# A change to a kernel

A Trainium2 kernel in raw Bass. Each change is traced through the code before it is run; then its result is given, and at the end why.

## The kernel

This version passes the check below. Parts that the changes do not touch are left out, as marked.

~~~python
from contextlib import ExitStack
import concourse.bass as bass
from concourse import mybir
F32 = mybir.dt.float32
BF16 = mybir.dt.bfloat16
F16 = mybir.dt.float16
I32 = mybir.dt.int32
U32 = mybir.dt.uint32
ALU = mybir.AluOpType
ACT = mybir.ActivationFunctionType
AX = mybir.AxisListType
P = 128
MASKED = -1.0e30
EPS = 1e-5
DROP = 4096
def decoder_layer(nc, x, ctx_in, w_qk, w_v, slope, wk, w_xv, bv, wq, bq, wo, bo,
                  gate_w, gate_b, expert_bias, w1, b1, w2, b2, out):
    B, S, D = x.shape
    SK = ctx_in.shape[1]
    E, _, F = w1.shape
    DC = D // P
    KC = 3
    SP_ = SK // KC
    FC = F // P
    FH = F // 2
    N = B * S
    TILES = -(-N // P)
    SLOTS = TILES + E - 1
    COLS = SLOTS + 2
    WE = 2 * DC * F
    BR = F + D
    SCALE = float(D) ** -0.5
    assert S <= P and SP_ * KC == SK and SP_ <= P and DC == 2 and FC * D == DC * F
    with ExitStack() as stack:
        def sb(name, shape, dt=F32):
            return stack.enter_context(nc.sbuf_tensor(name, shape, dt))
        def sem(name):
            return stack.enter_context(nc.semaphore(name))
        x2_rows = nc.dram_tensor("x2_rows", [N, D], F32, kind="Internal").ap()
        bias_parts = nc.dram_tensor("bias_parts", [3, E, BR], BF16, kind="Internal").ap()
        w_ex = sb("w_ex", [P, E * WE])
        bias_rows = sb("bias_rows", [P, E * BR], BF16)
        ident = sb("ident", [P, P])
        ones = sb("ones", [P, P])
# ... lines 45 to 49 left out
        wqk_s = sb("wqk_s", [P, DC, D])
        wvT = sb("wvT", [P, DC, D])
        a_x = sb("a_x", [P, DC, D])
        m_x = sb("m_x", [P, DC, D])
        c_x = sb("c_x", [P, DC])
        b_x = sb("b_x", [S, D])
        gwT = sb("gwT", [P, DC, E])
        gb = sb("gb", [S, E])
        shared = sb("shared", [P, 4480])
        raw = shared[:, 0:5 * DC * D].rearrange("p (n c d) -> p n c d", n=5, c=DC)
        raw_wv, raw_wo, raw_wq, raw_wk, raw_xv = (raw[:, n] for n in range(5))
        woT = shared[:, 2560:3072].rearrange("p (c d) -> p c d", c=DC)
        bst = shared[0:E, 3072:3072 + BR]
        gw_raw = sb("gw_raw", [E, D])
        gb_raw = sb("gb_raw", [S, 2, E])
        bq_col = sb("bq_col", [P, DC])
        bv_col = sb("bv_col", [P, DC])
        bv_wide = sb("bv_wide", [P, DC, S])
        bo_row = sb("bo_row", [1, D])
        slope_c = sb("slope_c", [S, 1])
        xw = [sb(f"xw{u}", [S, D]) for u in range(2)]
# ... lines 71 to 73 left out
        y1 = sb("y1", [S, D])
        x1 = sb("x1", [S, D])
        x1b = [sb(f"x1b{u}", [S, D]) for u in range(2)]
        x2 = sb("x2", [S, D])
        x2T = sb("x2T", [P, DC, S])
        cw_own = sb("cw_own", [SP_, KC, D])
        late = [(E - 1) * WE]
        def borrow(rows, *shape):
            n = shape[0] * (shape[1] if len(shape) == 2 else 1)
            v = w_ex[0:rows, late[0]:late[0] + n]
            late[0] += n
            assert late[0] <= E * WE
            return v.rearrange("p (a b) -> p a b", b=shape[1]) if len(shape) == 2 else v
        cw = [cw_own, borrow(SP_, KC, D)]
        xT = borrow(P, DC, S)
        gT = borrow(P, DC, S)
        uT = borrow(P, DC, S)
        x1T = borrow(P, DC, S)
# ... lines 92 to 97 left out
        st = sb("st", [P, 64])
        logit = sb("logit", [S, B, E])
        rt = sb("rt", [S, 2200])
        bpart = rt[0:E, 0:3 * BR // 2].bitcast(BF16).rearrange("p (n f) -> p n f", n=3)
# ... lines 102 to 119 left out
        bank = [stack.enter_context(nc.psum_tensor(f"bank{n}", [P, 512], F32)) for n in range(8)]
        def cols2(b, n=S):
            return bank[b][:, 0:DC * n].rearrange("p (c n) -> p c n", c=DC)
        names = """x_in0 x_in1 ctx_in0 ctx_in1 wqk_in wv_in weights_in small_in experts_in ident_ready ones_ready
            alibi_flat alibi_ready wide_ready tables_ready
            wvT_psum wvT_ready woT_psum woT_ready gwT_psum gwT_ready a_psum a_ready m_psum m_ready c_psum
            c_ready bx_psum bx_ready bias_split bias_stored bias_in bias_zeroed
# ... lines 127 to 133 left out
            hT0_psum hT1_psum hT0_ready hT1_ready y3_psum y3_ready y3_bn y3_agg y3_stats y3_rstd o_ready
            scattered0 scattered1 passed""".split()
        s = {n: sem(n) for n in names}
        x_in = [s["x_in0"], s["x_in1"]]
        c_in = [s["ctx_in0"], s["ctx_in1"]]
        gathered = [s["gathered0"], s["gathered1"]]
        scattered = [s["scattered0"], s["scattered1"]]
        idx_ready = [s["idx_ready0"], s["idx_ready1"]]
        oidx_ready = [s["oidx_ready0"], s["oidx_ready1"]]
        def wait(e, name, n):
            if not (isinstance(n, int) and n <= 0):
                e.wait_ge(s[name], n)
        def waited(e):
            e.sem_inc(s["passed"], 1)
        class Step:
            def __init__(self, t, u):
                self.t, self.u = t, u
                self.n = 2 * t + u
                self.a, self.b, self.c, self.d, self.g = (self.batch(k) for k in range(5))
            def batch(self, k):
                n = self.n - k
                return n if not isinstance(n, int) or 0 <= n < B else None
            def half(self, k):
                side = (self.u - k) % 2
                return side, self.t + (self.u - k - side) // 2
        STAGES = 5
        FULL = -(-(STAGES - 1) // 2)
        def run_steps(e, step, between=None):
            for n in range(2 * FULL):
                if between:
                    between(n)
                step(Step(n // 2, n % 2))
            with e.Fori(FULL, B // 2) as t:
                for u in range(2):
                    step(Step(t, u))
            for n in range(B, B + STAGES - 1):
                step(Step(n // 2, n % 2))
        block = stack.enter_context(nc.Block())
        @block.sync
        def _(sp):
            def load_x(k, step):
                side, before = step.half(k)
                if not (isinstance(before, int) and before == 0):
                    sp.wait_ge(s["y1_ready"], step.n - k - 1)
                sp.dma_start(xw[side][:, :], x[bass.ds(step.n - k, 1), :, :].rearrange("o s d -> (o s) d")).then_inc(x_in[side], 16)
            def load_ctx(k, step):
                side, before = step.half(k)
                if not (isinstance(before, int) and before == 0):
                    sp.wait_ge(s["ccT_psum"], step.n - k - 1)
                sp.dma_start(cw[side].rearrange("p c d -> p (c d)") if side else cw[side][:, :, :].rearrange("p c d -> p (c d)"),
                             ctx_in[bass.ds(step.n - k, 1), :, :].rearrange("o (p c) d -> (o p) (c d)", c=KC)).then_inc(c_in[side], 16)
            def load_weight(dst, src, name):
                sp.dma_start(dst, src.rearrange("(c p) e -> p c e", p=P)).then_inc(s[name], 16)
            def step(p):
                if p.g is not None:
                    sp.wait_ge(s["x2_ready"], p.g + 1)
                    sp.dma_start(x2_rows[bass.ds(p.g * S, S), :], x2[:, :]).then_inc(s["x2_stored"], 16)
                if p.batch(1) is not None and not (isinstance(p.n, int) and p.n < 3):
                    load_ctx(1, p)
                if p.batch(-1) is not None and not (isinstance(p.n, int) and p.n < 1):
                    load_x(-1, p)
            sp.sem_inc(s["x2_stored"], 16)
            load_x(0, Step(0, 0))
            load_weight(wqk_s[:, :, :], w_qk, "wqk_in")
            load_weight(raw_wv, w_v, "wv_in")
            load_x(0, Step(0, 1))
            for dst, src in ((raw_wo, wo), (raw_wq, wq), (raw_wk, wk), (raw_xv, w_xv)):
                load_weight(dst, src, "weights_in")
            load_ctx(0, Step(0, 0))
            load_ctx(0, Step(0, 1))
            for n in range(2 * FULL):
                step(Step(n // 2, n % 2))
            with sp.Fori(FULL, B // 2 - 1) as t:
                for u in range(2):
                    step(Step(t, u))
            for n in range(B - 2, B + STAGES - 1):
                step(Step(n // 2, n % 2))
        @block.gpsimd
        def _(pool):
            pool.memset(ident[:, :], 0.0).then_inc(s["ident_ready"], 1)
            pool.wait_ge(s["ident_ready"], 1)
            pool.affine_select(out=ident[:, :], in_=ident[:, :], compare_op=ALU.not_equal, fill=1.0, base=0,
                               pattern=[[-1, P]], channel_multiplier=1).then_inc(s["ident_ready"], 1)
            def rstd(n, k, rows):
                pool.wait_ge(s[f"y{n}_stats"], k + 1)
                pool.tensor_tensor(st[0:rows, 8 * n + 2:8 * n + 3], st[0:rows, 8 * n + 2:8 * n + 3], st[0:rows, 40:41],
                                   ALU.pow).then_inc(s[f"y{n}_rstd"], 1)
            def add_bias(p):
                side, before = p.half(2)
                pool.wait_ge(s["x1_ready"], p.c + 1)
                if not (isinstance(before, int) and before == 0):
                    pool.wait_ge(s["y2_ready"], p.c - 1)
                pool.wait_ge(s["bx_ready"], 1)
                pool.tensor_tensor(x1b[side][:, :], x1[:, :], b_x[:, :], ALU.add).then_inc(s["x1b_ready"], 1)
            pool.iota(iota_i[:, 0:P], pattern=[[1, P]], base=0, channel_multiplier=-1).then_inc(s["ones_ready"], 1)
            pool.iota(iota_i[:, P:2 * P], pattern=[[1, P]], base=0, channel_multiplier=0).then_inc(s["ones_ready"], 1)
            pool.iota(iota_i[:, 2 * P:2 * P + B], pattern=[[S, B]], base=0, channel_multiplier=1).then_inc(s["ones_ready"], 1)
            pool.memset(st[:, 40:41], -0.5).then_inc(s["ones_ready"], 1)
            pool.memset(ones[:, :], 1.0).then_inc(s["ones_ready"], 1)
            pool.memset(ones3[:, :], 0.0).then_inc(s["ident_ready"], 1)
            pool.memset(ones16[:, :], 1.0).then_inc(s["ones_ready"], 1)
            pool.wait_ge(s["ident_ready"], 3)
            pool.memset(ones3[0:3, :], 1.0).then_inc(s["ones_ready"], 1)
            pool.wait_ge(s["ones_ready"], 7)
            pool.affine_select(out=low16[:, :], in_=ones16[:, :], compare_op=ALU.is_gt, fill=0.0, base=0,
                               pattern=[[1, P]], channel_multiplier=-1).then_inc(s["ones_ready"], 1)
            pool.wait_ge(s["alibi_flat"], 1)
            pool.affine_select(out=alibi[:, :], in_=alibi[:, :], compare_op=ALU.is_ge, fill=MASKED, base=0,
                               pattern=[[-1, S]], channel_multiplier=1).then_inc(s["alibi_ready"], 1)
            pool.memset(bias_rows[:, :].bitcast(F32), 0.0).then_inc(s["bias_zeroed"], 1)
            pool.wait_ge(s["bias_split"], 1)
            pool.dma_start(bias_parts.rearrange("n e f -> e n f"), bpart[:, :, :]).then_inc(s["bias_stored"], 16)
            pool.wait_ge(s["bias_stored"], 16)
            pool.wait_ge(s["bias_zeroed"], 1)
            pool.dma_start(bias_rows[0:3, :], bias_parts.rearrange("n e f -> n (e f)")).then_inc(s["bias_in"], 16)
            def step(p):
                if p.c is not None:
                    rstd(1, p.c, S)
                if p.g is not None:
                    rstd(2, p.g, S)
                if p.c is not None:
                    add_bias(p)
            run_steps(pool, step)
            last_row = pool.to_reg(N - 1)
            def gather(u, k):
                pool.wait_ge(idx_ready[u], k + 1)
                waited(pool)
                pool.indirect_dma_start(xg[u], None, x2_rows, bass.IndirectOffsetOnAxis(ap=idx_in[u][:, :].bitcast(U32), axis=0),
                                        bounds_check=last_row, oob_is_err=False).then_inc(gathered[u], 16)
            def keep(u, k):
                pool.wait_ge(gathered[u], 16 * (k + 1))
                pool.wait_ge(s["y3_ready"], 2 * k + u + 1)
                waited(pool)
                pool.tensor_scalar(x_keep, xg[u], 1.0, 0.0, ALU.mult, ALU.add).then_inc(s["kept"], 1)
                pool.wait_ge(s["xgT_psum"], 2 * k + u + 1)
            pool.wait_ge(s["x2_stored"], 16 * (B + 1))
# ... lines 270 to 273 left out
            with pool.Fori(0, SLOTS // 2) as t:
                for u in range(2):
                    with pool.If(2 * t + u < used):
# ... lines 277 to 281 left out
                        pool.wait_ge(oidx_ready[u], t + 1)
                        waited(pool)
                        pool.indirect_dma_start(out.rearrange("b s d -> (b s) d"),
                                                bass.IndirectOffsetOnAxis(ap=idx_out[u][:, :].bitcast(U32), axis=0),
# ... lines 286 to 291 left out
        def _(act):
            def load_expert(e):
                act.dma_start(w_ex[:, bass.ds(e * WE, WE // 2)].rearrange("p (c f) -> p c f", c=DC),
                              w1[bass.ds(e, 1), :, :].rearrange("o (c p) f -> p (o c) f", p=P)).then_inc(s["experts_in"], 16)
                act.dma_start(w_ex[:, bass.ds(e * WE + WE // 2, WE // 2)].rearrange("p (c d) -> p c d", c=FC),
                              w2[bass.ds(e, 1), :, :].rearrange("o (c p) d -> p (o c) d", p=P)).then_inc(s["experts_in"], 16)
            def copy(dst, src, scale=1.0):
                return act.activation(dst, src, ACT.Copy, scale=scale)
            def step(p):
                if not isinstance(p.n, int) or 1 <= p.n < B:
                    load_expert(p.n - 1)
                if p.b is not None:
                    act.wait_ge(s["pT_psum"], p.b + 1)
                    copy(pT[:, :], bank[1][0:S, 0:S]).then_inc(s["pT_ready"], 1)
                if p.d is not None:
                    act.wait_ge(s["pcT_psum"], p.d + 1)
                    copy(pcT[:, :, :], bank[2][0:SP_, 0:KC * S].rearrange("p (c n) -> p c n", c=KC)).then_inc(s["pcT_ready"], 1)
                if p.b is not None:
                    act.wait_ge(s["uT_psum"], p.b + 1)
                    copy(uT[:, :, :], cols2(4)).then_inc(s["uT_ready"], 1)
                if p.a is not None:
                    act.wait_ge(s["xT_psum"], p.a + 1)
                    copy(xT[:, :, :], cols2(0)).then_inc(s["xT_ready"], 1)
                if p.d is not None:
                    act.wait_ge(s["ccT_psum"], p.d + 1)
                    copy(ccT[:, :, :], cols2(1)).then_inc(s["ccT_ready"], 1)
                if p.c is not None:
                    act.wait_ge(s["x1T_psum"], p.c + 1)
                    copy(x1T[:, :, :], cols2(3)).then_inc(s["x1T_ready"], 1)
                if p.a is not None:
                    act.wait_ge(s["gT_psum"], p.a + 1)
                    copy(gT[:, :, :], cols2(0), SCALE).then_inc(s["gT_ready"], 1)
                if p.g is not None:
                    act.wait_ge(s["x2T_psum"], p.g + 1)
                    copy(x2T[:, :, :], cols2(7)).then_inc(s["x2T_ready"], 1)
                if p.c is not None:
                    act.wait_ge(s["cT_psum"], p.c + 1)
                    copy(cT[:, 0, :], bank[5][:, 0:SK]).then_inc(s["cT_ready"], 1)
                    act.wait_ge(s["rT_psum"], p.c + 1)
                    act.wait_ge(s["c_ready"], 1)
                    for d in range(DC):
                        act.activation(rT[:, d, :], cols2(2)[:, d, :], ACT.Identity, bias=c_x[:, d:d + 1]).then_inc(s["rT_ready"], 1)
                if p.a is not None:
                    act.wait_ge(s["sc_max"], p.a + 1)
                    act.activation(pr[:, :], sc[:, :], ACT.Exp, bias=st[0:S, 0:1], accum_out=st[0:S, 1:2]).then_inc(s["p_ready"], 1)
                if p.c is not None:
                    act.wait_ge(s["sc2_max"], p.c + 1)
                    act.activation(pc[:, :], bank[5][0:S, 0:SK], ACT.Exp, bias=st[0:S, 2:3], accum_out=st[0:S, 3:4]).then_inc(s["pc_ready"], 1)
            def between(n):
                if n != 1:
                    return
                act.wait_ge(s["wvT_psum"], 1)
                copy(wvT[:, :, :], bank[4][:, :].rearrange("p (c d) -> p c d", c=DC)).then_inc(s["wvT_ready"], 1)
                act.wait_ge(s["woT_psum"], 1)
                copy(woT, bank[5][:, :].rearrange("p (c d) -> p c d", c=DC)).then_inc(s["woT_ready"], 1)
                act.wait_ge(s["a_psum"], 1)
                copy(a_x[:, :, :], bank[6][:, :].rearrange("p (c d) -> p c d", c=DC), SCALE).then_inc(s["a_ready"], 1)
                act.wait_ge(s["gwT_psum"], 1)
                copy(gwT[:, :, :], bank[2][:, 0:DC * E].rearrange("p (c d) -> p c d", c=DC)).then_inc(s["gwT_ready"], 1)
                act.wait_ge(s["m_psum"], 1)
                copy(m_x[:, :, :], bank[7][:, :].rearrange("p (c d) -> p c d", c=DC)).then_inc(s["m_ready"], 1)
                act.wait_ge(s["c_psum"], 1)
                copy(c_x[:, :], bank[5][:, 0:DC], SCALE).then_inc(s["c_ready"], 1)
                act.wait_ge(s["bx_psum"], 1)
                copy(b_x[:, :], bank[6][0:S, 0:D]).then_inc(s["bx_ready"], 1)
            for dst, src in ((gw_raw[:, :], gate_w), (bst[:, 0:F], b1), (bst[:, F:BR], b2),
                             (gb_raw[:, 0, :], gate_b.partition_broadcast(S)),
                             (gb_raw[:, 1, :], expert_bias.partition_broadcast(S)),
                             (slope_c[:, :], slope.partition_broadcast(S)),
                             (bo_row[:, :], bo.rearrange("(o d) -> o d", o=1)),
                             (bq_col[:, :], bq.rearrange("(c p) -> p c", p=P)),
                             (bv_col[:, :], bv.rearrange("(c p) -> p c", p=P))):
                act.dma_start(dst, src, allow_slow_non_contiguous=True).then_inc(s["small_in"], 16)
            run_steps(act, step, between)
            act.wait_ge(s["out2_psum"], B)
            act.wait_ge(s["x2_ready"], B)
            load_expert(E - 1)
            def xg_evacuated(n):
                act.wait_ge(s["xgT_psum"], n + 1)
                copy(xgT, cols2(6, P)).then_inc(s["xgT_ready"], 1)
            xg_evacuated(0)
            act.wait_ge(s["used_ready"], 1)
            used = act.value_load(slots_used[0:1, 0:1], min_val=TILES, max_val=SLOTS)
            with act.Fori(0, SLOTS // 2) as t:
                for u in range(2):
                    n = 2 * t + u
                    with act.If(n < used):
# ... lines 379 to 383 left out
                        act.wait_ge(s["hT1_psum"], n + 1)
                        copy(hidT[:, FC // 2:FC, :], bank[3][:, :].rearrange("p (c n) -> p c n", c=FC // 2)).then_inc(s["hT1_ready"], 1)
        @block.vector
        def _(dve):
            done = [0]
            def link(ins):
                done[0] += 1
                ins.then_inc(s["route"], 1)
                dve.wait_ge(s["route"], done[0])
            dve.wait_ge(s["ones_ready"], 8)
            dve.wait_ge(s["small_in"], 16 * 9)
            dve.tensor_copy(num[:, :], iota_i[0:S, P:2 * P])
            dve.tensor_copy(num16[:, :], iota_i[0:S, P:2 * P])
            link(dve.tensor_copy(sc[:, :], iota_i[0:S, 0:S]))
            dve.tensor_scalar(alibi[:, :], sc[:, :], slope_c[:, 0:1], None, ALU.mult).then_inc(s["alibi_flat"], 1)
            dve.tensor_tensor(gb[:, :], gb_raw[:, 0, :], gb_raw[:, 1, :], ALU.add).then_inc(s["logit_ready"], 1)
            dve.tensor_copy(bv_wide[:, :, :], bv_col[:, :].unsqueeze(2).to_broadcast([P, DC, S])).then_inc(s["wide_ready"], 1)
            def ln_mean(n, y, rows, k):
                part = st[0:rows, 38 + 6 * n:44 + 6 * n]
                dve.wait_ge(s[f"y{n}_ready"], k + 1 + (n == 3))
                dve.bn_stats(part, y).then_inc(s[f"y{n}_bn"], 1)
            def ln_merge(n, rows, k):
                part = st[0:rows, 38 + 6 * n:44 + 6 * n]
                dve.wait_ge(s[f"y{n}_bn"], k + 1)
                waited(dve)
                dve.bn_aggr(st[0:rows, 8 * n + 1:8 * n + 3], part).then_inc(s[f"y{n}_agg"], 1)
            def ln_var(n, rows, k):
                dve.wait_ge(s[f"y{n}_agg"], k + 1)
                dve.tensor_scalar(st[0:rows, 8 * n + 2:8 * n + 3], st[0:rows, 8 * n + 2:8 * n + 3], EPS, None,
                                  ALU.add).then_inc(s[f"y{n}_stats"], 1)
            def ln_apply(n, dst, y, rows, k):
                dve.wait_ge(s[f"y{n}_rstd"], k + 1)
                return dve.tensor_scalar(dst, y, st[0:rows, 8 * n + 1:8 * n + 2], st[0:rows, 8 * n + 2:8 * n + 3],
                                         ALU.subtract, ALU.mult)
            def step(p):
                if p.b is not None:
                    dve.wait_ge(s["p_ready"], p.b + 1)
                    dve.reciprocal(st[0:S, 4:5], st[0:S, 1:2]).then_inc(s["p_inv"], 1)
                if p.d is not None:
                    dve.wait_ge(s["pc_ready"], p.d + 1)
                    dve.reciprocal(st[0:S, 5:6], st[0:S, 3:4]).then_inc(s["pc_inv"], 1)
                if p.c is not None:
                    if not (isinstance(p.c, int) and p.c == 0):
                        dve.wait_ge(s["x1b_ready"], p.c)
                    ln_apply(1, x1[:, :], y1[:, :], S, p.c).then_inc(s["x1_ready"], 1)
                if p.g is not None:
                    dve.wait_ge(s["x2_stored"], 16 * p.g + 16)
                    ln_apply(2, x2[:, :], y2[:, :], S, p.g).then_inc(s["x2_ready"], 1)
                if p.c is not None:
                    dve.wait_ge(s["cT_psum"], p.c + 1)
                    dve.tensor_copy(cT[:, 1, :], bank[6][:, 0:SK]).then_inc(s["cT_ready"], 1)
                if p.a is not None:
                    dve.wait_ge(s["sc_psum"], p.a + 1)
                    dve.wait_ge(s["alibi_ready"], 1)
                    dve.tensor_tensor(sc[:, :], bank[3][0:S, 0:S], alibi[:, :], ALU.add).then_inc(s["sc_biased"], 1)
                    dve.wait_ge(s["sc_biased"], p.a + 1)
                    dve.tensor_reduce(st[0:S, 0:1], sc[:, :], AX.X, ALU.max, negate=True).then_inc(s["sc_max"], 1)
                if p.g is not None:
                    dve.wait_ge(s["gate_psum"], p.g + 1)
                    dve.wait_ge(s["logit_ready"], 1)
                    dve.tensor_tensor(logit[:, bass.ds(p.g, 1), :].rearrange("p o e -> p (o e)"), bank[7][0:S, 0:E],
                                      gb[:, :], ALU.add).then_inc(s["logit_ready"], 1)
                if p.c is not None:
                    dve.wait_ge(s["sc2_psum"], p.c + 1)
                    dve.tensor_reduce(st[0:S, 2:3], bank[5][0:S, 0:SK], AX.X, ALU.max, negate=True).then_inc(s["sc2_max"], 1)
                if p.b is not None:
                    dve.wait_ge(s["out1_psum"], p.b + 1)
                    dve.wait_ge(s["p_inv"], p.b + 1)
                    dve.scalar_tensor_tensor(y1[:, :], bank[4][0:S, 0:D], st[0:S, 4:5], xw[p.half(1)[0]][:, :],
                                             ALU.mult, ALU.add).then_inc(s["y1_ready"], 1)
                    ln_mean(1, y1[:, :], S, p.b)
                if p.d is not None:
                    dve.wait_ge(s["out2_psum"], p.d + 1)
                    dve.wait_ge(s["pc_inv"], p.d + 1)
                    dve.wait_ge(s["x1b_ready"], p.d + 1)
                    dve.scalar_tensor_tensor(y2[:, :], bank[6][0:S, 0:D], st[0:S, 5:6], x1b[p.half(3)[0]][:, :],
                                             ALU.mult, ALU.add).then_inc(s["y2_ready"], 1)
                if p.b is not None:
                    ln_merge(1, S, p.b)
                if p.d is not None:
                    ln_mean(2, y2[:, :], S, p.d)
                if p.b is not None:
                    ln_var(1, S, p.b)
                if p.d is not None:
                    ln_merge(2, S, p.d)
                    ln_var(2, S, p.d)
            def between(n):
                if n != 1:
                    return
                hi, mid, low = (bpart[:, n, :] for n in range(3))
                link(dve.tensor_copy(hi, bst))
                link(dve.tensor_tensor(bst, bst, hi, ALU.subtract))
                link(dve.tensor_copy(mid, bst))
                link(dve.tensor_tensor(bst, bst, mid, ALU.subtract))
                dve.tensor_copy(low, bst).then_inc(s["bias_split"], 1)
            run_steps(dve, step, between)
            at = [0]
            def room(*shape):
                n = 1
                for d in shape:
                    n *= d
                v = rt[:, at[0]:at[0] + n]
                at[0] += n
                if len(shape) == 2:
                    v = v.rearrange("p (a b) -> p a b", b=shape[1])
                if len(shape) == 3:
                    v = v.rearrange("p (a b c) -> p a b c", b=shape[1], c=shape[2])
                return v
            order = [0]
            def do(ins, *after):
                order[0] += 1
                ins.then_inc(s["route2"], 1)
                return order[0]
            def need(n):
                dve.wait_ge(s["route2"], n)
            def rows(v, n):
                return v.unsqueeze(1).to_broadcast([S, n, v.shape[-1]])
            def cols(v, n):
                return v.unsqueeze(2).to_broadcast([S, v.shape[-1], n])
# ... lines 503 to 607 left out
        def _(pe):
            def mm(dst, lhsT, rhs, k, last):
                return pe.matmul(dst, lhsT, rhs, start=(k == 0), stop=(k == last))
            def project(dst, weights, act_T):
                for e in range(DC):
                    for d in range(DC):
                        last = mm(dst[:, e, :], weights[:, d, e * P:(e + 1) * P], act_T[:, d, :], d, DC - 1)
                return last
            def flip(b, src, rows):
                for d in range(DC):
                    last = pe.transpose(cols2(b, rows)[:, d, :], src[:, d * P:(d + 1) * P], ident[0:rows, 0:rows])
                return last
            def flip_weights(b, src):
                dst = bank[b][:, :].rearrange("p (c d) -> p c d", c=DC)
                for d in range(DC):
                    for e in range(DC):
                        last = pe.transpose(dst[:, d, e * P:(e + 1) * P], src[:, e, d * P:(d + 1) * P], ident[:, :])
                return last
            def step(p):
                if p.b is not None:
                    pe.wait_ge(s["p_ready"], p.b + 1)
                    pe.transpose(bank[1][0:S, 0:S], pr[:, :], ident[0:S, 0:S]).then_inc(s["pT_psum"], 1)
                if p.d is not None:
                    pe.wait_ge(s["pc_ready"], p.d + 1)
# ... lines 632 to 634 left out
                if p.b is not None:
                    pe.wait_ge(s["pT_ready"], p.b + 1)
                    if not (isinstance(p.b, int) and p.b == 0):
                        pe.wait_ge(s["y1_ready"], p.b)
                    for d in range(DC):
                        last = mm(cols2(4)[:, d, :], xw[p.half(1)[0]][:, d * P:(d + 1) * P], pT[:, :], 0, 0)
                    last.then_inc(s["uT_psum"], 1)
                if p.a is not None:
                    side, before = p.half(0)
                    pe.wait_ge(x_in[side], 16 * (before + 1))
                    flip(0, xw[side], S).then_inc(s["xT_psum"], 1)
                if p.d is not None:
                    side, _ = p.half(3)
                    pe.wait_ge(s["pcT_ready"], p.d + 1)
# ... lines 649 to 652 left out
                if p.c is not None:
                    pe.wait_ge(s["x1_ready"], p.c + 1)
                    pe.wait_ge(s["sc_biased"], p.c + 2 if p.batch(1) is not None else B)
                    flip(3, x1, S).then_inc(s["x1T_psum"], 1)
                if p.a is not None:
                    pe.wait_ge(s["xT_ready"], p.a + 1)
                    pe.wait_ge(s["wqk_in"], 16)
                    project(cols2(0), wqk_s, xT).then_inc(s["gT_psum"], 1)
                if p.g is not None:
                    pe.wait_ge(s["x2_ready"], p.g + 1)
# ... lines 663 to 699 left out
                        last = mm(bank[6][0:S, 0:D], ccT[:, d, :], m_x[:, d, :], d, DC - 1)
                    last.then_inc(s["out2_psum"], 1)
            def between(n):
                if n != 1:
                    return
                pe.wait_ge(s["wv_in"], 16)
                flip_weights(4, raw_wv).then_inc(s["wvT_psum"], 1)
                pe.wait_ge(s["weights_in"], 16 * 4)
                flip_weights(5, raw_wo).then_inc(s["woT_psum"], 1)
                for d in range(DC):
                    for e in range(DC):
                        last = mm(bank[6][:, d * D:(d + 1) * D], raw_wq[:, e, d * P:(d + 1) * P], raw_wk[:, e, :], e, DC - 1)
                last.then_inc(s["a_psum"], 1)
                pe.wait_ge(s["small_in"], 16 * 9)
                for d in range(DC):
                    last = pe.transpose(bank[2][:, d * E:(d + 1) * E], gw_raw[:, d * P:(d + 1) * P], ident[0:E, 0:E])
                last.then_inc(s["gwT_psum"], 1)
                pe.wait_ge(s["woT_ready"], 1)
                for d in range(DC):
                    for e in range(DC):
                        last = mm(bank[7][:, d * D:(d + 1) * D], raw_xv[:, e, d * P:(d + 1) * P], woT[:, e, :], e, DC - 1)
                last.then_inc(s["m_psum"], 1)
                for d in range(DC):
                    for e in range(DC):
                        last = mm(bank[5][:, d:d + 1], raw_wk[:, e, d * P:(d + 1) * P], bq_col[:, e:e + 1], e, DC - 1)
                last.then_inc(s["c_psum"], 1)
                pe.wait_ge(s["a_ready"], 1)
                pe.wait_ge(s["wide_ready"], 1)
                pe.wait_ge(s["ones_ready"], 8)
                for e in range(DC):
                    mm(bank[6][0:S, 0:D], bv_wide[:, e, :], woT[:, e, :], e, DC)
                mm(bank[6][0:S, 0:D], ones[0:1, 0:S], bo_row[:, :], DC, DC).then_inc(s["bx_psum"], 1)
                for name in ("wvT_ready", "m_ready", "gwT_ready", "c_ready", "bx_ready"):
                    pe.wait_ge(s[name], 1)
            pe.wait_ge(s["ident_ready"], 3)
            run_steps(pe, step, between)
            pe.wait_ge(s["hot_ready"], 1)
# ... lines 737 to 748 left out
            def flip_rows(u, k):
                pe.wait_ge(gathered[u], 16 * (k + 1))
                flip(6, xg[u], P).then_inc(s["xgT_psum"], 1)
# ... lines 752 to 782 left out
_INS = ["x", "ctx_1024", "L0_attn_W_qk", "L0_attn_W_v", "L0_attn_alibi_slope", "L0_xattn_Wk", "L0_xattn_Wv",
        "L0_xattn_bv", "L0_xattn_Wq", "L0_xattn_bq", "L0_xattn_Wo", "L0_xattn_bo", "L0_ffn_gate_w", "L0_ffn_gate_b",
        "L0_ffn_expert_bias", "L0_ffn_w1", "L0_ffn_b1", "L0_ffn_w2", "L0_ffn_b2"]
def kernel(**inputs):
# ... lines 787 to 791 left out
    for name in _INS:
        a = np.ascontiguousarray(inputs[name])
        arrays[f"in_{name}"] = a
        args.append(nc.dram_tensor(f"in_{name}", a.shape, mybir.dt.from_np(a.dtype), kind="ExternalInput").ap())
    out = nc.dram_tensor("out_0", inputs["x"].shape, F32, kind="ExternalOutput").ap()
# ... lines 797 to 800 left out
~~~

## The check

Each version is built for the chip and then run in the instruction-level simulator with its race detector on. The run must end, and the outputs must be finite and agree with the reference within bounds. A version can fail by a data race, a semaphore race, a deadlock, NaN or inf, wrong values, a read of memory that it has not written, or a refusal by the build. The simulator fills memory that was never written with NaN and refuses most reads of bytes that still belong to an earlier tile. The race detector takes semaphore waits and drains, with what follows from them, as order. Queue order serves between TensorE's matmuls and transposes, except in the row-tile case below; on another engine it does not order a compute instruction's write after an earlier compute instruction's read, whatever the distance. It also counts as data races, when nothing orders them, two engines on one PSUM bank and 32-partition quadrant, reads included; two matmuls from different row tiles of one tiling mode into one bank and quadrant; and two Pool instructions in which different Q7 cores both read or both write the same 16 partitions, the cores being counted from each operand's start partition. A wait on an engine's compute instruction covers its earlier compute instructions. Most reads of SBUF or PSUM bytes last written under another tensor's name are refused, padding included.

## Change 1, to the kernel above

~~~diff
--- before.py
+++ after.py
@@ -77,7 +77,8 @@
         x2 = sb("x2", [S, D])
         x2T = sb("x2T", [P, DC, S])
         cw_own = sb("cw_own", [SP_, KC, D])
-        late = [(E - 1) * WE]
+        LATE = 2
+        late = [(E - LATE) * WE]
         def borrow(rows, *shape):
             n = shape[0] * (shape[1] if len(shape) == 2 else 1)
             v = w_ex[0:rows, late[0]:late[0] + n]
@@ -85,6 +86,7 @@
             assert late[0] <= E * WE
             return v.rearrange("p (a b) -> p a b", b=shape[1]) if len(shape) == 2 else v
         cw = [cw_own, borrow(SP_, KC, D)]
+        x_all = borrow(S, B, D)
         xT = borrow(P, DC, S)
         gT = borrow(P, DC, S)
         uT = borrow(P, DC, S)
@@ -120,7 +122,8 @@
         bank = [stack.enter_context(nc.psum_tensor(f"bank{n}", [P, 512], F32)) for n in range(8)]
         def cols2(b, n=S):
             return bank[b][:, 0:DC * n].rearrange("p (c n) -> p c n", c=DC)
-        names = """x_in0 x_in1 ctx_in0 ctx_in1 wqk_in wv_in weights_in small_in experts_in ident_ready ones_ready
+        names = """x0_in x_in xw_ready ctx_in0 ctx_in1 wqk_in wv_in
+            slope_in a_in m_in gate_in bias_raw_in experts_in ident_ready ones_ready
             alibi_flat alibi_ready wide_ready tables_ready
             wvT_psum wvT_ready woT_psum woT_ready gwT_psum gwT_ready a_psum a_ready m_psum m_ready c_psum
             c_ready bx_psum bx_ready bias_split bias_stored bias_in bias_zeroed
@@ -134,7 +137,6 @@
             hT0_psum hT1_psum hT0_ready hT1_ready y3_psum y3_ready y3_bn y3_agg y3_stats y3_rstd o_ready
             scattered0 scattered1 passed""".split()
         s = {n: sem(n) for n in names}
-        x_in = [s["x_in0"], s["x_in1"]]
         c_in = [s["ctx_in0"], s["ctx_in1"]]
         gathered = [s["gathered0"], s["gathered1"]]
         scattered = [s["scattered0"], s["scattered1"]]
@@ -171,43 +173,43 @@
         block = stack.enter_context(nc.Block())
         @block.sync
         def _(sp):
-            def load_x(k, step):
-                side, before = step.half(k)
-                if not (isinstance(before, int) and before == 0):
-                    sp.wait_ge(s["y1_ready"], step.n - k - 1)
-                sp.dma_start(xw[side][:, :], x[bass.ds(step.n - k, 1), :, :].rearrange("o s d -> (o s) d")).then_inc(x_in[side], 16)
             def load_ctx(k, step):
                 side, before = step.half(k)
                 if not (isinstance(before, int) and before == 0):
                     sp.wait_ge(s["ccT_psum"], step.n - k - 1)
                 sp.dma_start(cw[side].rearrange("p c d -> p (c d)") if side else cw[side][:, :, :].rearrange("p c d -> p (c d)"),
                              ctx_in[bass.ds(step.n - k, 1), :, :].rearrange("o (p c) d -> (o p) (c d)", c=KC)).then_inc(c_in[side], 16)
-            def load_weight(dst, src, name):
-                sp.dma_start(dst, src.rearrange("(c p) e -> p c e", p=P)).then_inc(s[name], 16)
+            def load(name, dst, src):
+                sp.dma_start(dst, src, allow_slow_non_contiguous=True).then_inc(s[name], 16)
+            def load_weight(name, dst, src):
+                load(name, dst, src.rearrange("(c p) e -> p c e", p=P))
             def step(p):
                 if p.g is not None:
                     sp.wait_ge(s["x2_ready"], p.g + 1)
                     sp.dma_start(x2_rows[bass.ds(p.g * S, S), :], x2[:, :]).then_inc(s["x2_stored"], 16)
                 if p.batch(1) is not None and not (isinstance(p.n, int) and p.n < 3):
                     load_ctx(1, p)
-                if p.batch(-1) is not None and not (isinstance(p.n, int) and p.n < 1):
-                    load_x(-1, p)
             sp.sem_inc(s["x2_stored"], 16)
-            load_x(0, Step(0, 0))
-            load_weight(wqk_s[:, :, :], w_qk, "wqk_in")
-            load_weight(raw_wv, w_v, "wv_in")
-            load_x(0, Step(0, 1))
-            for dst, src in ((raw_wo, wo), (raw_wq, wq), (raw_wk, wk), (raw_xv, w_xv)):
-                load_weight(dst, src, "weights_in")
+            load("x0_in", x_all[:, 0, :], x[0])
+            load_weight("wqk_in", wqk_s[:, :, :], w_qk)
+            load("slope_in", slope_c[:, :], slope.partition_broadcast(S))
+            load("x_in", x_all[:, 1:B, :], x[1:B].rearrange("b s d -> s b d"))
+            load_weight("wv_in", raw_wv, w_v)
+            load_weight("a_in", raw_wq, wq)
+            load_weight("a_in", raw_wk, wk)
+            load("a_in", bq_col[:, :], bq.rearrange("(c p) -> p c", p=P))
             load_ctx(0, Step(0, 0))
+            load_weight("m_in", raw_wo, wo)
+            load_weight("m_in", raw_xv, w_xv)
+            load("m_in", bv_col[:, :], bv.rearrange("(c p) -> p c", p=P))
+            load("m_in", bo_row[:, :], bo.rearrange("(o d) -> o d", o=1))
             load_ctx(0, Step(0, 1))
-            for n in range(2 * FULL):
-                step(Step(n // 2, n % 2))
-            with sp.Fori(FULL, B // 2 - 1) as t:
-                for u in range(2):
-                    step(Step(t, u))
-            for n in range(B - 2, B + STAGES - 1):
-                step(Step(n // 2, n % 2))
+            load("gate_in", gw_raw[:, :], gate_w)
+            load("gate_in", gb_raw[:, 0, :], gate_b.partition_broadcast(S))
+            load("gate_in", gb_raw[:, 1, :], expert_bias.partition_broadcast(S))
+            load("bias_raw_in", bst[:, 0:F], b1)
+            load("bias_raw_in", bst[:, F:BR], b2)
+            run_steps(sp, step)
         @block.gpsimd
         def _(pool):
             pool.memset(ident[:, :], 0.0).then_inc(s["ident_ready"], 1)
@@ -246,7 +248,18 @@
             pool.wait_ge(s["bias_stored"], 16)
             pool.wait_ge(s["bias_zeroed"], 1)
             pool.dma_start(bias_rows[0:3, :], bias_parts.rearrange("n e f -> n (e f)")).then_inc(s["bias_in"], 16)
+            def copy_x(p):
+                side, _ = p.half(0)
+                if isinstance(p.a, int):
+                    pool.wait_ge(s["x_in" if p.a else "x0_in"], 16)
+                if not (isinstance(p.a, int) and p.a < 2):
+                    pool.wait_ge(s["uT_psum"], p.a - 1)
+                waited(pool)
+                pool.tensor_scalar(xw[side][:, :], x_all[:, bass.ds(p.a, 1), :].rearrange("p o d -> p (o d)"),
+                                   1.0, 0.0, ALU.mult, ALU.add).then_inc(s["xw_ready"], 1)
             def step(p):
+                if p.a is not None:
+                    copy_x(p)
                 if p.c is not None:
                     rstd(1, p.c, S)
                 if p.g is not None:
@@ -298,8 +311,8 @@
             def copy(dst, src, scale=1.0):
                 return act.activation(dst, src, ACT.Copy, scale=scale)
             def step(p):
-                if not isinstance(p.n, int) or 1 <= p.n < B:
-                    load_expert(p.n - 1)
+                if not isinstance(p.n, int) or LATE <= p.n < B:
+                    load_expert(p.n - LATE)
                 if p.b is not None:
                     act.wait_ge(s["pT_psum"], p.b + 1)
                     copy(pT[:, :], bank[1][0:S, 0:S]).then_inc(s["pT_ready"], 1)
@@ -338,34 +351,28 @@
                     act.wait_ge(s["sc2_max"], p.c + 1)
                     act.activation(pc[:, :], bank[5][0:S, 0:SK], ACT.Exp, bias=st[0:S, 2:3], accum_out=st[0:S, 3:4]).then_inc(s["pc_ready"], 1)
             def between(n):
-                if n != 1:
-                    return
-                act.wait_ge(s["wvT_psum"], 1)
-                copy(wvT[:, :, :], bank[4][:, :].rearrange("p (c d) -> p c d", c=DC)).then_inc(s["wvT_ready"], 1)
-                act.wait_ge(s["woT_psum"], 1)
-                copy(woT, bank[5][:, :].rearrange("p (c d) -> p c d", c=DC)).then_inc(s["woT_ready"], 1)
-                act.wait_ge(s["a_psum"], 1)
-                copy(a_x[:, :, :], bank[6][:, :].rearrange("p (c d) -> p c d", c=DC), SCALE).then_inc(s["a_ready"], 1)
-                act.wait_ge(s["gwT_psum"], 1)
-                copy(gwT[:, :, :], bank[2][:, 0:DC * E].rearrange("p (c d) -> p c d", c=DC)).then_inc(s["gwT_ready"], 1)
-                act.wait_ge(s["m_psum"], 1)
-                copy(m_x[:, :, :], bank[7][:, :].rearrange("p (c d) -> p c d", c=DC)).then_inc(s["m_ready"], 1)
-                act.wait_ge(s["c_psum"], 1)
-                copy(c_x[:, :], bank[5][:, 0:DC], SCALE).then_inc(s["c_ready"], 1)
-                act.wait_ge(s["bx_psum"], 1)
-                copy(b_x[:, :], bank[6][0:S, 0:D]).then_inc(s["bx_ready"], 1)
-            for dst, src in ((gw_raw[:, :], gate_w), (bst[:, 0:F], b1), (bst[:, F:BR], b2),
-                             (gb_raw[:, 0, :], gate_b.partition_broadcast(S)),
-                             (gb_raw[:, 1, :], expert_bias.partition_broadcast(S)),
-                             (slope_c[:, :], slope.partition_broadcast(S)),
-                             (bo_row[:, :], bo.rearrange("(o d) -> o d", o=1)),
-                             (bq_col[:, :], bq.rearrange("(c p) -> p c", p=P)),
-                             (bv_col[:, :], bv.rearrange("(c p) -> p c", p=P))):
-                act.dma_start(dst, src, allow_slow_non_contiguous=True).then_inc(s["small_in"], 16)
+                if n == 1:
+                    act.wait_ge(s["wvT_psum"], 1)
+                    copy(wvT[:, :, :], bank[4][:, :].rearrange("p (c d) -> p c d", c=DC)).then_inc(s["wvT_ready"], 1)
+                if n == 2:
+                    act.wait_ge(s["a_psum"], 1)
+                    copy(a_x[:, :, :], bank[6][:, :].rearrange("p (c d) -> p c d", c=DC), SCALE).then_inc(s["a_ready"], 1)
+                    act.wait_ge(s["c_psum"], 1)
+                    copy(c_x[:, :], bank[5][:, 0:DC], SCALE).then_inc(s["c_ready"], 1)
+                    act.wait_ge(s["woT_psum"], 1)
+                    copy(woT, bank[7][:, :].rearrange("p (c d) -> p c d", c=DC)).then_inc(s["woT_ready"], 1)
+                if n == 3:
+                    act.wait_ge(s["m_psum"], 1)
+                    copy(m_x[:, :, :], bank[6][:, :].rearrange("p (c d) -> p c d", c=DC)).then_inc(s["m_ready"], 1)
+                    act.wait_ge(s["gwT_psum"], 1)
+                    copy(gwT[:, :, :], bank[2][:, 0:DC * E].rearrange("p (c d) -> p c d", c=DC)).then_inc(s["gwT_ready"], 1)
+                    act.wait_ge(s["bx_psum"], 1)
+                    copy(b_x[:, :], bank[7][0:S, 0:D]).then_inc(s["bx_ready"], 1)
             run_steps(act, step, between)
             act.wait_ge(s["out2_psum"], B)
             act.wait_ge(s["x2_ready"], B)
-            load_expert(E - 1)
+            for e in range(E - LATE, E):
+                load_expert(e)
             def xg_evacuated(n):
                 act.wait_ge(s["xgT_psum"], n + 1)
                 copy(xgT, cols2(6, P)).then_inc(s["xgT_ready"], 1)
@@ -391,13 +398,11 @@
                 ins.then_inc(s["route"], 1)
                 dve.wait_ge(s["route"], done[0])
             dve.wait_ge(s["ones_ready"], 8)
-            dve.wait_ge(s["small_in"], 16 * 9)
+            dve.wait_ge(s["slope_in"], 16)
             dve.tensor_copy(num[:, :], iota_i[0:S, P:2 * P])
             dve.tensor_copy(num16[:, :], iota_i[0:S, P:2 * P])
             link(dve.tensor_copy(sc[:, :], iota_i[0:S, 0:S]))
             dve.tensor_scalar(alibi[:, :], sc[:, :], slope_c[:, 0:1], None, ALU.mult).then_inc(s["alibi_flat"], 1)
-            dve.tensor_tensor(gb[:, :], gb_raw[:, 0, :], gb_raw[:, 1, :], ALU.add).then_inc(s["logit_ready"], 1)
-            dve.tensor_copy(bv_wide[:, :, :], bv_col[:, :].unsqueeze(2).to_broadcast([P, DC, S])).then_inc(s["wide_ready"], 1)
             def ln_mean(n, y, rows, k):
                 part = st[0:rows, 38 + 6 * n:44 + 6 * n]
                 dve.wait_ge(s[f"y{n}_ready"], k + 1 + (n == 3))
@@ -449,7 +454,10 @@
                 if p.b is not None:
                     dve.wait_ge(s["out1_psum"], p.b + 1)
                     dve.wait_ge(s["p_inv"], p.b + 1)
-                    dve.scalar_tensor_tensor(y1[:, :], bank[4][0:S, 0:D], st[0:S, 4:5], xw[p.half(1)[0]][:, :],
+                    dve.wait_ge(s["x0_in"], 16)
+                    dve.wait_ge(s["x_in"], 16)
+                    dve.scalar_tensor_tensor(y1[:, :], bank[4][0:S, 0:D], st[0:S, 4:5],
+                                             x_all[:, bass.ds(p.b, 1), :].rearrange("p o d -> p (o d)"),
                                              ALU.mult, ALU.add).then_inc(s["y1_ready"], 1)
                     ln_mean(1, y1[:, :], S, p.b)
                 if p.d is not None:
@@ -468,8 +476,14 @@
                     ln_merge(2, S, p.d)
                     ln_var(2, S, p.d)
             def between(n):
-                if n != 1:
+                if n == 1:
+                    dve.wait_ge(s["m_in"], 16 * 4)
+                    dve.tensor_copy(bv_wide[:, :, :], bv_col[:, :].unsqueeze(2).to_broadcast([P, DC, S])).then_inc(s["wide_ready"], 1)
+                    dve.wait_ge(s["gate_in"], 16 * 3)
+                    dve.tensor_tensor(gb[:, :], gb_raw[:, 0, :], gb_raw[:, 1, :], ALU.add).then_inc(s["logit_ready"], 1)
+                if n != 2:
                     return
+                dve.wait_ge(s["bias_raw_in"], 16 * 2)
                 hi, mid, low = (bpart[:, n, :] for n in range(3))
                 link(dve.tensor_copy(hi, bst))
                 link(dve.tensor_tensor(bst, bst, hi, ALU.subtract))
@@ -640,9 +654,8 @@
                         last = mm(cols2(4)[:, d, :], xw[p.half(1)[0]][:, d * P:(d + 1) * P], pT[:, :], 0, 0)
                     last.then_inc(s["uT_psum"], 1)
                 if p.a is not None:
-                    side, before = p.half(0)
-                    pe.wait_ge(x_in[side], 16 * (before + 1))
-                    flip(0, xw[side], S).then_inc(s["xT_psum"], 1)
+                    pe.wait_ge(s["xw_ready"], p.a + 1)
+                    flip(0, xw[p.half(0)[0]], S).then_inc(s["xT_psum"], 1)
                 if p.d is not None:
                     side, _ = p.half(3)
                     pe.wait_ge(s["pcT_ready"], p.d + 1)
@@ -700,37 +713,41 @@
                         last = mm(bank[6][0:S, 0:D], ccT[:, d, :], m_x[:, d, :], d, DC - 1)
                     last.then_inc(s["out2_psum"], 1)
             def between(n):
-                if n != 1:
-                    return
-                pe.wait_ge(s["wv_in"], 16)
-                flip_weights(4, raw_wv).then_inc(s["wvT_psum"], 1)
-                pe.wait_ge(s["weights_in"], 16 * 4)
-                flip_weights(5, raw_wo).then_inc(s["woT_psum"], 1)
-                for d in range(DC):
+                if n == 1:
+                    pe.wait_ge(s["wv_in"], 16)
+                    flip_weights(4, raw_wv).then_inc(s["wvT_psum"], 1)
+                    pe.wait_ge(s["wvT_ready"], 1)
+                if n == 2:
+                    pe.wait_ge(s["a_in"], 16 * 3)
+                    for d in range(DC):
+                        for e in range(DC):
+                            last = mm(bank[6][:, d * D:(d + 1) * D], raw_wq[:, e, d * P:(d + 1) * P], raw_wk[:, e, :], e, DC - 1)
+                    last.then_inc(s["a_psum"], 1)
+                    for d in range(DC):
+                        for e in range(DC):
+                            last = mm(bank[5][:, d:d + 1], raw_wk[:, e, d * P:(d + 1) * P], bq_col[:, e:e + 1], e, DC - 1)
+                    last.then_inc(s["c_psum"], 1)
+                    pe.wait_ge(s["m_in"], 16 * 4)
+                    flip_weights(7, raw_wo).then_inc(s["woT_psum"], 1)
+                    pe.wait_ge(s["a_ready"], 1)
+                    pe.wait_ge(s["c_ready"], 1)
+                if n == 3:
+                    pe.wait_ge(s["woT_ready"], 1)
+                    for d in range(DC):
+                        for e in range(DC):
+                            last = mm(bank[6][:, d * D:(d + 1) * D], raw_xv[:, e, d * P:(d + 1) * P], woT[:, e, :], e, DC - 1)
+                    last.then_inc(s["m_psum"], 1)
+                    pe.wait_ge(s["gate_in"], 16 * 3)
+                    for d in range(DC):
+                        last = pe.transpose(bank[2][:, d * E:(d + 1) * E], gw_raw[:, d * P:(d + 1) * P], ident[0:E, 0:E])
+                    last.then_inc(s["gwT_psum"], 1)
+                    pe.wait_ge(s["wide_ready"], 1)
+                    pe.wait_ge(s["ones_ready"], 8)
                     for e in range(DC):
-                        last = mm(bank[6][:, d * D:(d + 1) * D], raw_wq[:, e, d * P:(d + 1) * P], raw_wk[:, e, :], e, DC - 1)
-                last.then_inc(s["a_psum"], 1)
-                pe.wait_ge(s["small_in"], 16 * 9)
-                for d in range(DC):
-                    last = pe.transpose(bank[2][:, d * E:(d + 1) * E], gw_raw[:, d * P:(d + 1) * P], ident[0:E, 0:E])
-                last.then_inc(s["gwT_psum"], 1)
-                pe.wait_ge(s["woT_ready"], 1)
-                for d in range(DC):
-                    for e in range(DC):
-                        last = mm(bank[7][:, d * D:(d + 1) * D], raw_xv[:, e, d * P:(d + 1) * P], woT[:, e, :], e, DC - 1)
-                last.then_inc(s["m_psum"], 1)
-                for d in range(DC):
-                    for e in range(DC):
-                        last = mm(bank[5][:, d:d + 1], raw_wk[:, e, d * P:(d + 1) * P], bq_col[:, e:e + 1], e, DC - 1)
-                last.then_inc(s["c_psum"], 1)
-                pe.wait_ge(s["a_ready"], 1)
-                pe.wait_ge(s["wide_ready"], 1)
-                pe.wait_ge(s["ones_ready"], 8)
-                for e in range(DC):
-                    mm(bank[6][0:S, 0:D], bv_wide[:, e, :], woT[:, e, :], e, DC)
-                mm(bank[6][0:S, 0:D], ones[0:1, 0:S], bo_row[:, :], DC, DC).then_inc(s["bx_psum"], 1)
-                for name in ("wvT_ready", "m_ready", "gwT_ready", "c_ready", "bx_ready"):
-                    pe.wait_ge(s[name], 1)
+                        mm(bank[7][0:S, 0:D], bv_wide[:, e, :], woT[:, e, :], e, DC)
+                    mm(bank[7][0:S, 0:D], ones[0:1, 0:S], bo_row[:, :], DC, DC).then_inc(s["bx_psum"], 1)
+                    for name in ("m_ready", "gwT_ready", "bx_ready"):
+                        pe.wait_ge(s[name], 1)
             pe.wait_ge(s["ident_ready"], 3)
             run_steps(pe, step, between)
             pe.wait_ge(s["hot_ready"], 1)
~~~

### Trace

1. Hunks in order.
 - `late` starts at `(E - 2) * WE`; `x_all` [S, B, D] is borrowed from `w_ex`.
 - Semaphores: `x_in0/1`, `weights_in`, `small_in` go; `x0_in`, `x_in`, `xw_ready`, `slope_in`, `a_in`, `m_in`, `gate_in`, `bias_raw_in` come.
 - SP: `load_x` goes; x is loaded in two DMAs; the small loads move here from Activation; the loop becomes `run_steps(sp, step)`.
 - Pool: `copy_x` writes `xw[side]` from `x_all`, first in each `step`.
 - Activation: `load_expert(p.n - LATE)`; `between` spread over n = 1, 2, 3; two experts loaded late.
 - Vector: `slope_in` wait; `y1` reads `x_all`; `bv_wide` and `gb` move to `between(1)`, the bias split to `between(2)`.
 - PE: waits `xw_ready` instead of `x_in[side]`; `between` spread, with banks 5, 6 and 7 reassigned.

2. Space. `w_ex` keeps its size, so SBUF does not grow. The borrowed room goes from WE to 2*WE columns. With `hidT[:, FC // 2:FC, :]` filled from a 512-column bank of 128-wide chunks, FC = 8, F = 1024 and WE = 4096. The old borrows fitted 4096. The old expert loads were B-1 in steps plus one late; covering E experts gives B = E. For B = 8, `x_all` takes 8*256 = 2048 columns, so at most 6144 of 8192 are used. The assert in `borrow` holds.

3. Expert loads. With B = E = 8, n = 2 and 3 load experts 0 and 1, the loop n = 4..7 loads 2..5, and the late loop loads 6 and 7. Each expert is loaded once and `experts_in` reaches the same total. Does a late load overwrite `x_all` while it is read? The Vector engine's last read of it is `y1` for batch B-1, earlier in its queue than the last `x2_ready`. Pool's last read feeds `xw_ready`, which PE waits on before its last `out2_psum`. Activation waits `out2_psum >= B` and `x2_ready >= B`; both reads are covered.

4. DMA counts. `a_in` gets three DMAs and is waited at 48; `m_in` four and 64; `gate_in` three and 48; `bias_raw_in` two and 32; `x0_in`, `x_in` and `slope_in` one each and 16. Every wait asks for the full total, so no partial completion can meet one. The Trainium skill's DMA page (DMA: Bandwidth & Descriptors) says only the full increment means the data landed, and these waits respect it.

5. SP loop. `run_steps` runs n = 0..3, the loop 4..7, then 8..11. `load_ctx(1, p)` is skipped below n = 3; n = 3 loads batch 2, n = 4 batch 3, and n = 8 batch 7. Batches 0 and 1 are loaded up front. All eight contexts are covered once.

6. `copy_x` reuse of `xw`. At a = 2 the copy writes `xw[0]` after `uT_psum >= 1`, so batch 0's `uT` product, the last PE reader, is finished, and the flip of batch 0 is earlier on PE. At a = 5 it waits for 4, which covers batch 3. The Vector engine no longer reads `xw`. In the loop no `x_in` wait is issued, but the static step a = 1 has already waited for it. The operands are SBUF on Pool, which is legal. The slot rule holds.

7. PE reader: `pe.wait_ge(s["xw_ready"], p.a + 1)` precedes `flip(0, xw[p.half(0)[0]], S)`. At n = 0 it needs `xw_ready >= 1`. The only increment is in `copy_x`, in Pool's `step`, reached only from `run_steps(pool, step)`. What does Pool wait for before that call? In order, the unchanged prologue contains:
 - `pool.wait_ge(s["alibi_flat"], 1)`
 - `pool.wait_ge(s["bias_split"], 1)`
 - `pool.wait_ge(s["bias_stored"], 16)`
 - `pool.wait_ge(s["bias_zeroed"], 1)`
 `alibi_flat` comes from the Vector prologue, which needs `ones_ready >= 8` and `slope_in`. Pool gives eight `ones_ready` increments before that wait: three iotas, the `st` memset, `ones`, `ones16`, `ones3[0:3]`, and the `low16` select. That part proceeds.

8. Who gives `bias_split`? Only `dve.tensor_copy(low, bst).then_inc(s["bias_split"], 1)`, in the Vector `between`. The new guard is `if n != 2: return`. `run_steps` calls `between(n)` and then `step(n)`, so the Vector order is between(0), step(0), between(1), step(1), between(2). The split sits behind the Vector steps 0 and 1.

9. Can Vector step 0 end? At n = 0 only `p.a` is set. It issues `dve.wait_ge(s["sc_psum"], 1)`, then `alibi_ready`, then adds `bank[3]` to `alibi`. `sc_psum` announces PE's scores of batch 0. The line that increments it is left out. The printed reader takes `bank[3]` from PE, and PE's step 0 has `p.b`, `p.c`, `p.d` and `p.g` all None, so its first action is the `xw_ready` wait. Before `run_steps`, PE only waits on `ident_ready`, and `between(0)` does nothing. The scores of x cannot exist before x has been flipped from `xw[0]`.

10. The chain is closed:
 - Pool stands at `bias_split >= 1`, before `copy_x(0)`.
 - PE stands at `xw_ready >= 1`, before the flip of batch 0.
 - Vector stands at `sc_psum >= 1` in step 0, before `between(2)`.
 - `bias_split` is in `between(2)`.
 Could the old placement have had the same cycle? There, PE waited `x_in[side]`, incremented by an SP DMA that needs nothing from Pool. PE and Vector finished step 0 without Pool's steps, and `between(1)` gave `bias_split`. Pool's first needed work was `rstd(1, 0)` in step 2. That slack is gone with the copy placed on Pool. Even a split left at `between(1)` would be behind Vector step 0.

11. Does anything release Pool from elsewhere? The `bias_raw_in` DMAs on SP have no dependency on this chain and land, but they do not increment `bias_split`. Activation at step 0 waits `xT_psum >= 1`, so it also stops.

12. The remaining `between` work, briefly. Bank 7 holds the `raw_wo` transpose at n = 2 and the `b_x` product at n = 3; `woT_ready` is waited on before the latter. Bank 6 at n = 3 follows `a_ready`, and bank 5 follows `c_ready`. `a_x`, `c_x` and `woT` are produced before the first batch-c use at n = 2; `m_x` and `b_x` are produced at n = 3. At n = 2, Pool's `add_bias` waits `bx_ready`, which PE and Activation give in their `between(3)`; Vector step 2 asks nothing of `x1b_ready` for c = 0. Pool's step 3 copy then follows; PE needs `xw_ready >= 4` only in step 3, after `between(3)`. No second cycle shows in the printed lines.

13. Weighing. No earlier race or illegal operand shows in the prologue: the x DMAs write columns apart from `cw[1]`, and the first readers wait. The cycle of step 10 holds on every schedule, since each edge is program order or a sole increment, and it is met at the first batch. The forecast is a deadlock with Pool at `bias_split`, PE at `xw_ready` and Vector at `sc_psum`.

Verdict before the run: it deadlocks (chance of passing: 3 in 100).

### Result

The version deadlocked.

~~~text
DeadlockException: Deadlock detected!
simulate(): machine quiescent with 21 timeline(s) still parked — deadlock:
  core 0 I-1199: parked on SemWait { wait: SyncWait { sync_type: semaphore, id: 102, ant_name: Some("xw_ready"), wait_mode: sem_ge_imm, wait_value: Some(1), wait_reg: None }, receive_overhead_ns: 29 }
  core 0 I-153: parked on SemWait { wait: SyncWait { sync_type: semaphore, id: 133, ant_name: Some("bias_split"), wait_mode: sem_ge_imm, wait_value: Some(1), wait_reg: None }, receive_overhead_ns: 8 }
  core 0 I-363: parked on SemWait { wait: SyncWait { sync_type: semaphore, id: 137, ant_name: Some("xT_psum"), wait_mode: sem_ge_imm, wait_value: Some(1), wait_reg: None }, receive_overhead_ns: 8 }
[cut]
~~~

## Trying a fix

Step 10 found this fault. The `xw_ready` wait for 1 is PE's, `bias_split` for 1 is Pool's, and `xT_psum` for 1 is Activation's stop of step 11; the message is cut before Vector's line. `copy_x(0)` and `copy_x(1)` must run before Pool waits for a split in Vector's `between(2)`, so the wait moves into Pool's `between`.

~~~diff
--- before.py
+++ after.py
@@ -244,9 +244,12 @@
                                pattern=[[-1, S]], channel_multiplier=1).then_inc(s["alibi_ready"], 1)
             pool.memset(bias_rows[:, :].bitcast(F32), 0.0).then_inc(s["bias_zeroed"], 1)
-            pool.wait_ge(s["bias_split"], 1)
-            pool.dma_start(bias_parts.rearrange("n e f -> e n f"), bpart[:, :, :]).then_inc(s["bias_stored"], 16)
-            pool.wait_ge(s["bias_stored"], 16)
-            pool.wait_ge(s["bias_zeroed"], 1)
-            pool.dma_start(bias_rows[0:3, :], bias_parts.rearrange("n e f -> n (e f)")).then_inc(s["bias_in"], 16)
+            def between(n):
+                if n != 3:
+                    return
+                pool.wait_ge(s["bias_split"], 1)
+                pool.dma_start(bias_parts.rearrange("n e f -> e n f"), bpart[:, :, :]).then_inc(s["bias_stored"], 16)
+                pool.wait_ge(s["bias_stored"], 16)
+                pool.wait_ge(s["bias_zeroed"], 1)
+                pool.dma_start(bias_rows[0:3, :], bias_parts.rearrange("n e f -> n (e f)")).then_inc(s["bias_in"], 16)
             def copy_x(p):
                 side, _ = p.half(0)
@@ -267,5 +270,5 @@
                 if p.c is not None:
                     add_bias(p)
-            run_steps(pool, step)
+            run_steps(pool, step, between)
             last_row = pool.to_reg(N - 1)
             def gather(u, k):
~~~

Pool now issues the copies of batches 0, 1 and 2 before `bias_split`. Its step 2 waits for `x1_ready`, which Vector gives after `between(2)`, so the split precedes Pool's `between(3)`. `bx_ready` comes from PE and Activation, which need only the third copy there. Counts and space stay the same, and `bias_stored` still precedes `rstd(1, 1)`, hence Vector's later use of `rt`. The left-out lines on `experts_in` and the banks could still hide a second fault. Chance of passing: 82 in 100.

The patched version passed the check.

The pass confirms that the cycle is gone and that no second fault shows under this check; the patched version was not run on a chip. The patch cures the fault: Pool copies batches 0 to 2 before its wait. It gives up the early bias DMAs, and `copy_x(3)` now waits for `bias_stored`. Pool's `between(2)` would also serve by the code. In the forecast, "need only the third copy there" is false: PE's step 2 also waits for `x1_ready`, which needs `rstd(1, 0)`.

## Why change 1 failed

The rule comes from the code: each engine runs its queue in order, so work that another engine needs in its first step must not stand behind a wait whose only source follows that step. Before the change Pool's prologue wait was harmless: SP's DMA filled `xw`, PE and Vector ended step 0 without Pool's steps, and the split ran in `between(1)`. A chip would hang too, since the waits are ordinary semaphore waits that nothing can meet (not run).

The trace in hindsight. The forecast was right. Steps 7 to 10 decided it, and they hold. The eight `ones_ready` increments, the DMA totals 48, 64, 48 and 32, and the 6144 of 8192 columns recount correctly. The equality of B and E in steps 2 and 3 rests on the assumption that the old loads covered every expert; the value 8 itself is assumed, since no shape is printed. Step 9 rested on left-out PE lines for the source of `sc_psum`. The message confirms the Pool, PE and Activation waits of steps 10 and 11. The pass of the patched version fits the view in step 12 that the printed lines show no second cycle.

To carry over. When work that another engine needs in its first step moves onto a new engine's queue, list every wait already ahead of it there, and check that each one's source does not lie behind that first step, above all when the same change moves the source later.
